# A change to a kernel

A Trainium2 kernel in raw Bass. Each change is traced through the code before it is run; then its result is given, and at the end why.

## The inputs

The reference program's inputs, by name, type and shape:

~~~text
x: float32 [128, 64, 512]
adj: bool [128, 64, 64]
L0_gnn_ln1_g: float32 [512]
L0_gnn_ln1_b: float32 [512]
L0_gnn_ln2_g: float32 [512]
L0_gnn_ln2_b: float32 [512]
L0_gnn_Wq: float32 [512, 512]
L0_gnn_bq: float32 [512]
L0_gnn_Wk: float32 [512, 512]
L0_gnn_bk: float32 [512]
L0_gnn_Wv: float32 [512, 512]
L0_gnn_bv: float32 [512]
L0_gnn_Wo: float32 [512, 512]
L0_gnn_bo: float32 [512]
L0_gnn_W1: float32 [512, 2048]
L0_gnn_b1: float32 [2048]
L0_gnn_W2: float32 [2048, 512]
L0_gnn_b2: float32 [512]
~~~

## The kernel

This version passes the check below. Parts that the changes do not touch are left out, as marked.

~~~python
from contextlib import ExitStack
import concourse.bass as bass
from concourse import mybir
F32 = mybir.dt.float32
F32R = mybir.dt.float32r
U8 = mybir.dt.uint8
ALU = mybir.AluOpType
ACT = mybir.ActivationFunctionType
AX = mybir.AxisListType
P = 128
GRAPHS, NODES, HID = 128, 64, 512
HEADS = 8
HD = HID // HEADS
FF = 4 * HID
TOKENS = GRAPHS * NODES
KC = HID // P
FC = FF // P
TILES = 4
GT = TILES * P
NG = TOKENS // GT
EPS = 1e-5
SCALE = HD ** -0.5
NEG = -1.0e9 / SCALE
UNITS = 3 * KC
ORDER = [("S", 0), ("U", 0), ("U", 1), ("S", 1), ("U", 2), ("P", 0), ("U", 3), ("S", 2), ("O", 0), ("U", 4),
         ("P", 1), ("U", 5), ("S", 3), ("W", 0), ("U", 6), ("O", 1), ("P", 2), ("U", 7), ("W", 1), ("O", 2),
         ("U", 8), ("P", 3), ("U", 9), ("W", 2), ("O", 3), ("U", 10), ("U", 11), ("W", 3)]
FIRST_UNITS = [3 * m + which for which in range(3) for m in range(KC)]
LATE_UNITS = [3 * t + 2 for t in range(TILES)]
LAST_ORDER = [("S", 0), ("L", 2), ("S", 1), ("L", 5), ("P", 0), ("S", 2), ("L", 8), ("O", 0), ("P", 1), ("S", 3),
              ("L", 11), ("O", 1), ("W", 0), ("P", 2), ("W", 1), ("O", 2), ("P", 3), ("M", 0), ("M", 1),
              ("W", 2), ("M", 2), ("M", 3), ("O", 3), ("F", 0), ("W", 3)]
LIN = 4
WCH = 8
PIECES = [(1, 0)] + [p for c in range(1, WCH) for p in ((1, c), (2, c - 1))] + [(2, WCH - 1)]
RAW = 2
BLK = 32
QUADS = P // BLK
HR = 4
LAG = 2
def kinds_of(g):
    if not isinstance(g, int):
        return "SPOWUN"
    return ("SPOW" if g >= 0 else "") + ("U" if 0 <= g + 1 < NG else "") + ("N" if 0 <= g < NG - 2 else "")
def order_of(g):
    if isinstance(g, int) and g < 0:
        return [("U", j) for j in FIRST_UNITS if g == -1] + [("T", k) for k in range(KC)]
    if is_last(g):
        return LAST_ORDER
    late = LATE_UNITS if isinstance(g, int) and g == NG - 2 else []
    return [(k, n) for k, n in ORDER if k in kinds_of(g) and not (k == "U" and n in late)]
def units_through(g, j):
    order = FIRST_UNITS if is_first(g) else list(range(UNITS))
    if is_last(g):
        order = [i for i in order if i not in LATE_UNITS] + LATE_UNITS
    return UNITS * g + order.index(j) + 1
def lin_uses(g):
    return [(g, k, n) for k, n in order_of(g) if k in "UTOWL"]
def ring_place(g, kind, n):
    if isinstance(g, int):
        uses = [u for i in range(-2, g + 1) for u in lin_uses(i)]
        at = uses.index((g, kind, n))
        return at % LIN, uses[at - LIN] if at >= LIN else None
    uses = lin_uses(g)
    at = [u[1:] for u in uses].index((kind, n))
    assert len(uses) % LIN == 0 and len(lin_uses(-2) + lin_uses(-1) + lin_uses(0)) % LIN == 0
    return at % LIN, uses[at - LIN] if at >= LIN else (g - 1, *uses[at - LIN][1:])
def bank_of(g, kind, n):
    return ring_place(g, kind, n)[0]
def wait(eng, sem, value):
    if not isinstance(value, int) or value > 0:
        eng.wait_ge(sem, value)
def is_first(g):
    return isinstance(g, int) and g == 0
def is_last(g):
    return isinstance(g, int) and g == NG - 1
def wait_apart(eng, sem, value, passed):
    wait(eng, sem, value)
    if not isinstance(value, int):
        eng.sem_inc(passed, 1)
def split3(pe, out, lhs, rhs, first, last):
    pe.matmul(out, lhs[1], rhs[0], start=first, stop=False)
    pe.matmul(out, lhs[0], rhs[1], start=False, stop=False)
    return pe.matmul(out, lhs[0], rhs[0], start=False, stop=last)
def adj_layer(nc, x_dram, adj, ln1_g, ln1_b, ln2_g, ln2_b, wq, bq, wk, bk, wv, bv, wo, bo, w1, b1, w2, b2, out_dram):
    x1_dram = nc.dram_tensor("x1_scratch", (TOKENS, HID), F32, kind="Internal").ap()
# ... lines 87 to 91 left out
    with ctx:
        def placer(stack):
            return lambda name, shape, dt=F32: stack.enter_context(nc.sbuf_tensor(name, shape, dt))
        def sem(name):
            return ctx.enter_context(nc.semaphore(name))
        sb = placer(ctx)
        ident = sb("ident", [P, P])
        minus_half = sb("minus_half", [P, TILES])
        cols = sb("cols", [P, 4, KC])
        mlp_cols = sb("mlp_cols", [P, 2, KC])
        b1_cols = sb("b1_cols", [P, FC])
# ... lines 103 to 105 left out
        rstd = sb("rstd", [P, TILES])
        row_max = sb("row_max", [P, HEADS])
        row_sum = sb("row_sum", [P, HEADS])
        row_inv = sb("row_inv", [P, HEADS])
        start = nc.sbuf_base
        with ExitStack() as phase:
            sb = placer(phase)
            wqkv_hi, wqkv_lo = ([sb(f"w{c}_{s}", [P, KC, HID], F32R) for c in "qkv"] for s in ("hi", "lo"))
            nxT_hi = sb("nxT_hi", [P, KC, GT], F32R)
            nxT_lo = sb("nxT_lo", [P, KC, GT], F32R)
            z1T = sb("z1T", [P, KC, GT])
            x = [sb(f"x{i}", [P, TILES, HID]) for i in range(2)]
            qT0 = sb("qT0", [P, KC, GT])
            kT0 = sb("kT0", [P, TILES, KC, 2, 2, NODES])
            v0 = sb("v0", [P, TILES, HID])
            early_end = nc.sbuf_base
            wo_hi, wo_lo = (sb(f"wo_{s}", [P, KC, HID], F32R) for s in ("hi", "lo"))
            xres = sb("xres", [P, 2, HID])
            bv_all = sb("bv_all", [P, HID])
            bo_all = sb("bo_all", [P, HID])
            qT = [qT0, sb("qT1", [P, KC, GT])]
            kT = [kT0, sb("kT1", [P, TILES, KC, 2, 2, NODES])]
            v = [v0, sb("v1", [P, TILES, HID])]
            softmax = sb("softmax", [P, 2, 2, HEADS, NODES])
            scores, expd = softmax[:, 0], softmax[:, 1]
            prob = sb("prob", [P, 2, HEADS, NODES])
            probT = sb("probT", [P, 2, KC, 2, 2, NODES])
            attT_hi = sb("attT_hi", [P, 2, HID], F32R)
            attT_lo = sb("attT_lo", [P, 2, HID], F32R)
            mask = sb("mask", [P, 2, TILES, NODES], U8)
            w_hi, w_lo = wqkv_hi + [wo_hi], wqkv_lo + [wo_lo]
        with ExitStack() as phase:
            sb = placer(phase)
            assert nc.sbuf_base == start
            w1_hi, w1_lo = (sb(f"w1_{s}", [P, KC, FF], F32R) for s in ("hi", "lo"))
            mlp_nxT_hi = sb("mlp_nxT_hi", [P, KC, GT], F32R)
            mlp_nxT_lo = sb("mlp_nxT_lo", [P, KC, GT], F32R)
            z2T = sb("z2T", [P, KC, GT])
            x1_0 = sb("x1_0", [P, TILES, HID])
            zn = sb("zn", [P, TILES, HID])
            raw = sb("raw", [P, RAW, KC * FF // WCH])
            hT = sb("hT", [P, 2, GT])
            assert nc.sbuf_base <= early_end
            w2_hi, w2_lo = (sb(f"w2_{s}", [P, FC, HID], F32R) for s in ("hi", "lo"))
            x1 = [x1_0, sb("x1_1", [P, TILES, HID])]
            hT_hi = sb("hT_hi", [P, HR, GT], F32R)
            hT_lo = sb("hT_lo", [P, HR, GT], F32R)
            b2_all = sb("b2_all", [P, HID])
        with ExitStack() as phase:
            lin = [phase.enter_context(nc.psum_tensor(f"lin{i}", [P, GT], F32)) for i in range(LIN)]
            ps_scores = phase.enter_context(nc.psum_tensor("ps_scores", [P, 2, HEADS, NODES], F32))
            ps_probT = phase.enter_context(nc.psum_tensor("ps_probT", [P, 2, KC, P], F32))
        with ExitStack() as phase:
            ps_out = [phase.enter_context(nc.psum_tensor(f"ps_out{i}", [P, HID], F32)) for i in range(TILES)]
            ps_t = [phase.enter_context(nc.psum_tensor(f"ps_t{i}", [P, GT], F32)) for i in range(2)]
            ps_h = [phase.enter_context(nc.psum_tensor(f"ps_h{i}", [P, GT], F32)) for i in range(2)]
        raw_w = [qT[1][:, :, :], v[1][:, :, :], softmax.rearrange("p s b h n -> p (s b) (h n)"), qT[1][:, :, :]]
        x0_loaded = [sem(f"x0_loaded{t}") for t in range(TILES)]
        x_loaded = [sem(f"x_loaded{i}") for i in range(2)]
        mask_loaded = [sem(f"mask_loaded{i}") for i in range(2)]
        xres_loaded = [sem(f"xres_loaded{i}") for i in range(2)]
        x1_stored = [sem(f"x1_stored{i}") for i in range(2)]
        w_loaded, w_hi_done, w_lo_done = ([sem(f"w{c}_{s}") for c in "qkvo"] for s in ("loaded", "hi_done", "lo_done"))
        cols_loaded, rows_loaded, mlp_cols_loaded = sem("cols_loaded"), sem("rows_loaded"), sem("mlp_cols_loaded")
        filled, ident_done = sem("filled"), sem("ident_done")
        k_zeroed, probT_zeroed = sem("k_zeroed"), sem("probT_zeroed")
        stats_done, moments_done, var_done = sem("stats_done"), sem("moments_done"), sem("var_done")
        rstd_done, zn_done, t_done = sem("rstd_done"), sem("zn_done"), sem("t_done")
        z_transposed = sem("z_transposed")
        nx_done, nx_hi_done, nx_split = sem("nx_done"), sem("nx_hi_done"), sem("nx_split")
        u_done, q_done, k_done, v_done = sem("u_done"), sem("q_done"), sem("k_done"), sem("v_done")
        s_done, neg_filled, masked, max_done = sem("s_done"), sem("neg_filled"), sem("masked"), sem("max_done")
        shifted, exp_done, sum_done, inv_done = sem("shifted"), sem("exp_done"), sem("sum_done"), sem("inv_done")
        prob_done, pt_done, probT_done = sem("prob_done"), sem("pt_done"), sem("probT_done")
        o_done, att_hi_done, att_split = sem("o_done"), sem("att_hi_done"), sem("att_split")
        mask_passed, fill_passed, stats_passed = sem("mask_passed"), sem("fill_passed"), sem("stats_passed")
        proj_done, xres_biased, x1_done = sem("proj_done"), sem("xres_biased"), sem("x1_done")
        x1_loaded = [sem(f"x1_loaded{i}") for i in range(2)]
        out_stored = [sem(f"out_stored{i}") for i in range(2)]
        raw_loaded = [sem(f"raw_loaded{i}") for i in range(RAW)]
        b2_loaded = sem("b2_loaded")
        piece_hi, piece_lo = sem("piece_hi"), sem("piece_lo")
        mlp_stats_done, mlp_moments_done, mlp_var_done = (sem(f"mlp_{s}_done") for s in ("stats", "moments", "var"))
        mlp_rstd_done, mlp_zn_done, mlp_t_done = (sem(f"mlp_{s}_done") for s in ("rstd", "zn", "t"))
        mlp_nx_done, mlp_nx_hi_done, mlp_nx_split = sem("mlp_nx_done"), sem("mlp_nx_hi_done"), sem("mlp_nx_split")
        mlp_stats_passed, zn_passed, first_t_done = sem("mlp_stats_passed"), sem("zn_passed"), sem("first_t_done")
        up_done, gelu_done, h_hi_done = sem("up_done"), sem("gelu_done"), sem("h_hi_done")
        h_split, down_done, tile_summed = sem("h_split"), sem("down_done"), sem("tile_summed")
        x1_biased, out_done = sem("x1_biased"), sem("out_done")
        def piece_views(n):
            which, c = PIECES[n]
            per, rows, source, hi, lo = ((FF // WCH, KC, w1_cols, w1_hi, w1_lo) if which == 1 else
                                         (FC // WCH, FC // WCH, w2_rows, w2_hi, w2_lo))
            cut = slice(c * per, (c + 1) * per)
            cut = (slice(None), slice(None), cut) if which == 1 else (slice(None), cut)
            return raw[:, n % RAW, :].rearrange("p (c n) -> p c n", c=rows), source[cut], hi[cut], lo[cut]
        block = ctx.enter_context(nc.Block())
        @block.sync
        def _(sp):
            def load_x(g, par):
                if isinstance(g, int) and g < 4:
                    wait(sp, t_done, KC * (g - 1))
                else:
                    sp.wait_ge(z_transposed, g - 3)
                sp.dma_start(x[par][:, :, :], x_groups[g]).then_inc(x_loaded[par], 16)
            def load_mask(g, par):
                with nc.allow_non_contiguous_dma(reason="rows of 64 flags"):
                    sp.dma_start(mask[:, par], adj_groups[g]).then_inc(mask_loaded[par], 16)
            def load_xres(g, t):
                wait(sp, x1_stored[t % 2], 16 * (2 * g + t // 2))
                sp.dma_start(xres[:, t % 2], x_tiles[g * TILES + t]).then_inc(xres_loaded[t % 2], 16)
            def store_x1(g, t):
                sp.wait_ge(x1_done, TILES * g + t + 1)
                sp.dma_start(x1_tiles[g * TILES + t], xres[:, t % 2]).then_inc(x1_stored[t % 2], 16)
            def body(g, par):
                if not isinstance(g, int) or g + 3 < NG:
                    load_x(g + 3, 1 - par)
                if "U" in kinds_of(g):
                    load_mask(g + 1, 1 - par)
                load_xres(g, 0)
                load_xres(g, 1)
                if is_last(g):
                    sp.wait_ge(proj_done, TILES * g)
                    load_x1(0, 0)
                    for n in range(RAW):
                        load_piece(n)
                store_x1(g, 0)
                load_xres(g, 2)
                store_x1(g, 1)
                load_xres(g, 3)
                if is_last(g):
                    load_piece(RAW)
                store_x1(g, 2)
                store_x1(g, 3)
            def load_piece(n):
                wait(sp, piece_lo, n - RAW + 1)
                to, source, _, _ = piece_views(n)
                sp.dma_start(to, source).then_inc(raw_loaded[n % RAW], 16)
            def load_x1(g, par):
                wait(sp, out_stored[par], 32 * (g - par) if not isinstance(g, int) else 64 * (g // 2))
                sp.dma_start(x1[par][:, :, :], x1_groups[g]).then_inc(x1_loaded[par], 16)
            def mlp_body(g, par):
                if not isinstance(g, int) or g + 1 < NG:
                    load_x1(g + 1, 1 - par)
                if is_first(g):
                    for n in range(RAW + 2, len(PIECES)):
                        load_piece(n)
                for t in range(TILES):
                    sp.wait_ge(out_done, TILES * g + t + 1)
                    sp.dma_start(out_tiles[g * TILES + t], x1[par][:, t, :]).then_inc(out_stored[par], 16)
# ... lines 256 to 282 left out
        def _(pool):
            pool.memset(ident[:, :], 0.0).then_inc(filled, 1)
            pool.memset(minus_half[:, :], -0.5).then_inc(filled, 1)
            pool.wait_ge(filled, 2)
            pool.affine_select(out=ident[:, :], in_=ident[:, :], compare_op=ALU.not_equal, fill=1.0,
                               base=0, pattern=[[-1, P]], channel_multiplier=1).then_inc(ident_done, 1)
            def rstd_of(g):
                pool.wait_ge(var_done, g + 1)
                pool.tensor_tensor(rstd[:, :], var_eps[:, :], minus_half[:, :], ALU.pow).then_inc(rstd_done, 1)
            def fill_neg(g, t):
                wait_apart(pool, exp_done, TILES * g + t - 1, fill_passed)
                pool.memset(scores[:, t % 2], NEG).then_inc(neg_filled, 1)
            def bias_xres(g, t):
                pool.wait_ge(xres_loaded[t % 2], 16 * (2 * g + t // 2 + 1))
                pool.tensor_tensor(xres[:, t % 2], xres[:, t % 2], bo_all[:, :], ALU.add).then_inc(xres_biased, 1)
            def body(g):
                fill_neg(g, 0)
                fill_neg(g, 1)
                bias_xres(g, 0)
                bias_xres(g, 1)
                fill_neg(g, 2)
                if "N" in kinds_of(g):
                    rstd_of(g + 2)
                fill_neg(g, 3)
                if is_last(g):
                    mlp_rstd(0)
                    split_lo(0)
                    split_lo(1)
                bias_xres(g, 2)
                bias_xres(g, 3)
            def mlp_rstd(g):
                pool.wait_ge(mlp_var_done, g + 1)
                pool.tensor_tensor(rstd[:, :], var_eps[:, :], minus_half[:, :], ALU.pow).then_inc(mlp_rstd_done, 1)
            def bias_x1(g, par, t):
                pool.wait_ge(mlp_zn_done, TILES * g + t + 1)
                pool.tensor_tensor(x1[par][:, t, :], x1[par][:, t, :], b2_all[:, :], ALU.add).then_inc(x1_biased, 1)
            def split_lo(n):
                pool.wait_ge(piece_hi, n + 1)
                source, _, hi, lo = piece_views(n)
                pool.tensor_tensor(lo, source, hi.bitcast(F32), ALU.subtract).then_inc(piece_lo, 1)
            def mlp_ln(g, par):
                mlp_rstd(g)
                for t in range(TILES):
                    bias_x1(g, par, t)
            def zero_kT(par):
                pool.memset(kT[par][:, :, :, :, :, :], 0.0).then_inc(k_zeroed, 1)
            def weight_lo(i, part):
                pool.wait_ge(w_hi_done[i], 1)
                pool.tensor_tensor(w_lo[i][:, part, :], raw_w[i][:, part], w_hi[i][:, part, :].bitcast(F32),
                                   ALU.subtract).then_inc(w_lo_done[i], 1)
            zero_kT(0)
            rstd_of(0)
            weight_lo(0, slice(KC // 2, KC))
            weight_lo(1, slice(0, KC))
            zero_kT(1)
            for par in range(2):
                pool.memset(probT[:, par], 0.0).then_inc(probT_zeroed, 1)
            rstd_of(1)
            pool.wait_ge(rows_loaded, 16 * 2)
            pool.wait_ge(w_lo_done[2], 1)
            body(0)
            with pool.Fori(1, NG - 4, 2) as g:
                body(g)
                body(g + 1)
            for g in range(NG - 3, NG):
                body(g)
            for m in range(FC):
                if m + LAG < len(PIECES):
                    split_lo(m + LAG)
                if m == 3:
                    mlp_rstd(1)
                if m == 7:
                    pool.wait_ge(b2_loaded, 16)
                if 7 <= m < 7 + TILES:
                    bias_x1(0, 0, m - 7)
                if 11 <= m < 11 + TILES:
                    bias_x1(1, 1, m - 11)
            with pool.Fori(1, NG - 2, 2) as g:
                mlp_ln(g + 1, 0)
                mlp_ln(g + 2, 1)
        @block.scalar
        def _(act):
            with nc.allow_non_contiguous_dma(reason="one value per channel"):
                for i, b in enumerate((ln1_g, ln1_b, bq, bk)):
                    act.dma_start(cols[:, i], b.rearrange("(c p) -> p c", p=P)).then_inc(cols_loaded, 16)
            def weight_hi(i):
                act.wait_ge(w_loaded[i], 16)
                act.activation(w_hi[i][:, :, :], raw_w[i], ACT.Copy).then_inc(w_hi_done[i], 1)
            def affine(g, k):
                source = z1T[:, k]
                if isinstance(g, int) and g < 2:
                    source = lin[bank_of(g - 2, "T", k)][:, :]
                    act.wait_ge(t_done, KC * g + k + 1)
                    wait(act, nx_split, KC * (g - 1) + k + 1)
                else:
                    act.wait_ge(z_transposed, g - 1)
                act.activation(z1T[:, k], source, ACT.Identity, scale=cols[:, 0, k:k + 1],
                               bias=cols[:, 1, k:k + 1]).then_inc(nx_done, 1)
            def nx_hi(g, k):
                act.wait_ge(nx_done, KC * g + k + 1)
                act.wait_ge(u_done, UNITS * g)
                act.activation(nxT_hi[:, k], z1T[:, k], ACT.Copy).then_inc(nx_hi_done, 1)
            def take_q(g, par, m, bank):
                act.wait_ge(u_done, units_through(g, 3 * m))
                act.activation(qT[par][:, m, :], lin[bank][:, :], ACT.Identity,
                               bias=cols[:, 2, m:m + 1]).then_inc(q_done, 1)
            def take_k(g, par, m, bank):
                act.wait_ge(u_done, units_through(g, 3 * m + 1))
                for h in range(2):
                    rows = slice(h * HD, (h + 1) * HD)
                    act.activation(kT[par][rows, :, m, :, h, :],
                                   lin[bank][rows, :].rearrange("p (t a n) -> p t a n", a=2, n=NODES), ACT.Identity,
                                   bias=cols[rows, 3, m:m + 1]).then_inc(k_done, 1)
            def exponent(g, t):
                act.wait_ge(shifted, TILES * g + t + 1)
                wait(act, prob_done, TILES * g + t - 1)
                act.activation(expd[:, t % 2], scores[:, t % 2], ACT.Exp, scale=SCALE).then_inc(exp_done, 1)
            def take_probT(g, t):
                act.wait_ge(pt_done, TILES * g + t + 1)
                wait(act, o_done, TILES * g + t - 1)
                for h in range(2):
                    for a in range(2):
                        act.activation(probT[a * NODES:(a + 1) * NODES, t % 2, :, h, a, :],
                                       ps_probT[h * NODES:(h + 1) * NODES, t % 2, :, a * NODES:(a + 1) * NODES],
                                       ACT.Copy).then_inc(probT_done, 1)
            def att_hi(g, t):
                act.wait_ge(o_done, TILES * g + t + 1)
                wait(act, proj_done, TILES * g + t - 1)
                act.activation(attT_hi[:, t % 2], lin[bank_of(g, "O", t)][:, :], ACT.Copy)\
                   .then_inc(att_hi_done, 1)
            def body(g, par):
                def unit(j):
                    if "U" in kinds_of(g):
                        take = take_q if j % 3 == 0 else take_k
                        take(g + 1, 1 - par, j // 3, bank_of(g, "U", j))
                unit(0)
                exponent(g, 0)
                unit(1)
                exponent(g, 1)
                take_probT(g, 0)
                unit(3)
                exponent(g, 2)
                att_hi(g, 0)
                unit(4)
                take_probT(g, 1)
                exponent(g, 3)
                unit(6)
                att_hi(g, 1)
                take_probT(g, 2)
                unit(7)
                att_hi(g, 2)
                take_probT(g, 3)
                unit(9)
                att_hi(g, 3)
                unit(10)
                if "N" in kinds_of(g):
                    for k in range(KC):
                        affine(g + 2, k)
                    for k in range(KC):
                        nx_hi(g + 2, k)
# ... lines 443 to 461 left out
            def split_hi(n):
                act.wait_ge(raw_loaded[n % RAW], 16 * (n // RAW + 1))
                source, _, hi, _ = piece_views(n)
                act.activation(hi, source, ACT.Copy).then_inc(piece_hi, 1)
            def mlp_affine(g, k):
                if is_first(g):
                    act.wait_ge(first_t_done, k + 1)
                else:
                    act.wait_ge(mlp_t_done, g)
                act.activation(z2T[:, k], ps_t[k % 2][:, :] if is_first(g) else z2T[:, k], ACT.Identity,
                               scale=mlp_cols[:, 0, k:k + 1],
                               bias=mlp_cols[:, 1, k:k + 1]).then_inc(mlp_nx_done, 1)
            def mlp_body(g):
                for m in range(FC):
                    n = FC * g + m
                    act.wait_ge(up_done, n + 1)
                    wait(act, h_split, n - 1)
                    act.activation(hT[:, m % 2], ps_h[m % 2][:, :], ACT.Gelu,
                                   bias=b1_cols[:, m:m + 1]).then_inc(gelu_done, 1)
                    if is_first(g) and m == 0:
                        act.wait_ge(proj_done, TILES * NG)
                        act.wait_ge(x1_done, TILES * NG)
                    act.wait_ge(gelu_done, n + 1)
                    wait(act, down_done, n - HR + 1)
                    act.activation(hT_hi[:, m % HR], hT[:, m % 2], ACT.Copy).then_inc(h_hi_done, 1)
                    if is_first(g) and m + LAG < len(PIECES):
# ... lines 488 to 496 left out
            for k in range(KC):
                affine(0, k)
            weight_hi(1)
            act.dma_start(bv_all[:, :], bv.partition_broadcast(P)).then_inc(rows_loaded, 16)
            act.dma_start(bo_all[:, :], bo.partition_broadcast(P)).then_inc(rows_loaded, 16)
            with nc.allow_non_contiguous_dma(reason="one value per channel"):
                for to, b in ((mlp_cols[:, 0], ln2_g), (mlp_cols[:, 1], ln2_b), (b1_cols[:, :], b1)):
                    act.dma_start(to, b.rearrange("(c p) -> p c", p=P)).then_inc(mlp_cols_loaded, 16)
            weight_hi(2)
            for m in range(KC):
                take_q(0, 0, m, bank_of(-1, "U", 3 * m))
            weight_hi(3)
            act.wait_ge(k_zeroed, 1)
            for m in range(KC):
                take_k(0, 0, m, bank_of(-1, "U", 3 * m + 1))
            for k in range(KC):
                affine(1, k)
                nx_hi(1, k)
            for i in range(4):
                act.wait_ge(w_lo_done[i], 2 if i == 0 else 1)
            act.wait_ge(k_zeroed, 2)
            body(0, 0)
            with act.Fori(1, NG - 4, 2) as g:
                body(g, 1)
                body(g + 1, 0)
            for g in range(NG - 3, NG - 1):
                body(g, g % 2)
            last_body(NG - 1)
            mlp_body(0)
            with act.Fori(1, NG - 2, 2) as g:
                mlp_body(g)
                mlp_body(g + 1)
            mlp_body(NG - 1)
        @block.vector
        def _(dve):
            def weight_lo(i, part):
                dve.wait_ge(w_hi_done[i], 1)
                dve.tensor_tensor(w_lo[i][:, part, :], raw_w[i][:, part], w_hi[i][:, part, :].bitcast(F32),
                                  ALU.subtract).then_inc(w_lo_done[i], 1)
            def ln_stats(g, par, t):
                if is_first(g):
                    dve.wait_ge(x0_loaded[t], 16)
                elif t == 0:
                    dve.wait_ge(x_loaded[par], 8 * (g + par))
                dve.bn_stats(stats[:, t, :], x[par][:, t, :]).then_inc(stats_done, 1)
            def ln_var(g):
                wait_apart(dve, stats_done, TILES * (g + 1), stats_passed)
                for t in range(TILES):
                    dve.bn_aggr(moments[:, t, :], stats[:, t, :]).then_inc(moments_done, 1)
                dve.wait_ge(moments_done, TILES * (g + 1))
                dve.tensor_scalar(var_eps[:, :], moments[:, :, 1], EPS, None, ALU.add).then_inc(var_done, 1)
            def ln_norm(g, par, t):
                dve.wait_ge(rstd_done, g + 1)
                dve.tensor_scalar(x[par][:, t, :], x[par][:, t, :], moments[:, t, 0:1], rstd[:, t:t + 1],
                                  ALU.subtract, ALU.mult).then_inc(zn_done, 1)
            def blocks_transposed(to, source, i, j):
                tokens, channels = (slice(q * BLK, (q + 1) * BLK) for q in (i, j))
                return dve.transpose(to[channels, :, :].rearrange("p k (t n) -> p t k n", n=P)[:, :, :, tokens],
                                     source[tokens, :, :].rearrange("p t (k n) -> p t k n", n=P)[:, :, :, channels])
            def ln_transpose(g, par, first, last):
                for n in range(first, last):
                    if n == 0:
                        dve.wait_ge(nx_split, KC * g)
                        wait_apart(dve, zn_done, TILES * (g + 1), zn_passed)
                    ins = blocks_transposed(z1T, x[par], n // QUADS, n % QUADS)
                    if n == QUADS * QUADS - 1:
                        ins.then_inc(z_transposed, 1)
            def nx_lo(g, k):
                if is_first(g):
                    dve.wait_ge(nx_done, KC * g + k + 1)
                    dve.tensor_copy(nxT_hi[:, k], z1T[:, k]).then_inc(nx_hi_done, 1)
                dve.wait_ge(nx_hi_done, KC * g + k + 1)
                dve.tensor_tensor(nxT_lo[:, k], z1T[:, k], nxT_hi[:, k].bitcast(F32),
                                  ALU.subtract).then_inc(nx_split, 1)
            def take_v(g, par, t, bank):
                dve.wait_ge(u_done, units_through(g, 3 * t + 2))
                dve.tensor_tensor(v[par][:, t, :], lin[bank][:, :], bv_all[:, :], ALU.add).then_inc(v_done, 1)
            def mask_and_shift(g, par, t):
                n = TILES * g + t
                if t == 0:
                    dve.wait_ge(mask_loaded[par], 8 * (g - par) + 16)
                dve.wait_ge(neg_filled, n + 1)
                wait_apart(dve, s_done, n + 1, mask_passed)
                flags = mask[:, par, t, :].unsqueeze(1).broadcast_to((P, HEADS, NODES))
                dve.copy_predicated(scores[:, t % 2], flags, ps_scores[:, t % 2]).then_inc(masked, 1)
                dve.wait_ge(masked, n + 1)
                dve.tensor_reduce(row_max[:, :], scores[:, t % 2], AX.X, ALU.max).then_inc(max_done, 1)
                dve.wait_ge(max_done, n + 1)
                dve.tensor_tensor(scores[:, t % 2], scores[:, t % 2],
                                  row_max[:, :].unsqueeze(2).broadcast_to((P, HEADS, NODES)),
                                  ALU.subtract).then_inc(shifted, 1)
            def normalise(g, t):
                n = TILES * g + t
                dve.wait_ge(exp_done, n + 1)
                dve.tensor_reduce(row_sum[:, :], expd[:, t % 2], AX.X, ALU.add).then_inc(sum_done, 1)
                dve.wait_ge(sum_done, n + 1)
                dve.reciprocal(row_inv[:, :], row_sum[:, :]).then_inc(inv_done, 1)
                dve.wait_ge(inv_done, n + 1)
                wait(dve, pt_done, n - 1)
                dve.tensor_tensor(prob[:, t % 2], expd[:, t % 2],
                                  row_inv[:, :].unsqueeze(2).broadcast_to((P, HEADS, NODES)),
                                  ALU.mult).then_inc(prob_done, 1)
            def att_lo(g, t):
                bank = bank_of(g, "O", t)
                n = TILES * g + t
                dve.wait_ge(att_hi_done, n + 1)
                dve.tensor_tensor(attT_lo[:, t % 2], lin[bank][:, :], attT_hi[:, t % 2].bitcast(F32),
                                  ALU.subtract).then_inc(att_split, 1)
            def residual(g, t):
                bank = bank_of(g, "W", t)
                n = TILES * g + t
                dve.wait_ge(proj_done, n + 1)
                dve.wait_ge(xres_biased, n + 1)
                dve.tensor_tensor(xres[:, t % 2], lin[bank][:, :], xres[:, t % 2], ALU.add).then_inc(x1_done, 1)
            def body(g, par):
                def unit_v(t):
                    if ("U", 3 * t + 2) in order_of(g):
                        take_v(g + 1, 1 - par, t, bank_of(g, "U", 3 * t + 2))
                ln = "N" in kinds_of(g)
                mask_and_shift(g, par, 0)
                if ln:
                    ln_stats(g + 2, par, 0)
                    ln_stats(g + 2, par, 1)
                normalise(g, 0)
                mask_and_shift(g, par, 1)
                unit_v(0)
                if ln:
                    ln_stats(g + 2, par, 2)
                    ln_stats(g + 2, par, 3)
                    ln_var(g + 2)
                normalise(g, 1)
                mask_and_shift(g, par, 2)
                att_lo(g, 0)
                if ln:
                    ln_norm(g + 2, par, 0)
                    ln_norm(g + 2, par, 1)
                unit_v(1)
                normalise(g, 2)
                mask_and_shift(g, par, 3)
                residual(g, 0)
                if ln:
                    ln_norm(g + 2, par, 2)
                    ln_norm(g + 2, par, 3)
                att_lo(g, 1)
                normalise(g, 3)
                if ln:
                    ln_transpose(g + 2, par, 0, 4)
                residual(g, 1)
                att_lo(g, 2)
                if ln:
                    ln_transpose(g + 2, par, 4, 5)
                unit_v(2)
                if ln:
                    ln_transpose(g + 2, par, 5, 12)
                residual(g, 2)
                att_lo(g, 3)
                if ln:
                    ln_transpose(g + 2, par, 12, 16)
                unit_v(3)
                if ln:
                    for k in range(KC):
                        nx_lo(g + 2, k)
                residual(g, 3)
            def last_body(g, par):
                def late_v(t):
                    take_v(g, par, t, bank_of(g, "L", 3 * t + 2))
# ... lines 663 to 693 left out
            def mlp_ln_stats(g, par, t):
                if t == 0:
                    dve.wait_ge(x1_loaded[par], 8 * (g - par) + 16)
                dve.bn_stats(stats[:, t, :], x1[par][:, t, :]).then_inc(mlp_stats_done, 1)
            def mlp_ln_var(g):
                wait_apart(dve, mlp_stats_done, TILES * (g + 1), mlp_stats_passed)
                for t in range(TILES):
                    dve.bn_aggr(moments[:, t, :], stats[:, t, :]).then_inc(mlp_moments_done, 1)
                dve.wait_ge(mlp_moments_done, TILES * (g + 1))
                dve.tensor_scalar(var_eps[:, :], moments[:, :, 1], EPS, None, ALU.add).then_inc(mlp_var_done, 1)
            def mlp_ln_norm(g, par, t):
                dve.wait_ge(mlp_rstd_done, g + 1)
                if isinstance(g, int) and g == 1:
                    dve.wait_ge(first_t_done, KC)
                else:
                    wait(dve, mlp_t_done, g - 1)
                dve.tensor_scalar(zn[:, t, :], x1[par][:, t, :], moments[:, t, 0:1], rstd[:, t:t + 1],
                                  ALU.subtract, ALU.mult).then_inc(mlp_zn_done, 1)
            def mlp_transpose(g, n):
                if n == 0:
                    wait(dve, mlp_nx_split, KC * g)
                    wait_apart(dve, mlp_zn_done, TILES * (g + 1), zn_passed)
                ins = blocks_transposed(z2T, zn, n // QUADS, n % QUADS)
                if n == QUADS * QUADS - 1:
                    ins.then_inc(mlp_t_done, 1)
            def mlp_split_nx(g, k):
                dve.wait_ge(mlp_nx_done, KC * g + k + 1)
                wait(dve, up_done, FC * g)
                dve.tensor_copy(mlp_nxT_hi[:, k], z2T[:, k]).then_inc(mlp_nx_hi_done, 1)
                dve.wait_ge(mlp_nx_hi_done, KC * g + k + 1)
                dve.tensor_tensor(mlp_nxT_lo[:, k], z2T[:, k], mlp_nxT_hi[:, k].bitcast(F32),
                                  ALU.subtract).then_inc(mlp_nx_split, 1)
            def mlp_body(g, par):
# ... lines 727 to 745 left out
                for t in range(TILES):
                    if t < TILES - 1:
                        dve.wait_ge(tile_summed, (TILES - 1) * g + t + 1)
                    else:
                        dve.wait_ge(down_done, FC * (g + 1))
                    dve.wait_ge(x1_biased, TILES * g + t + 1)
                    dve.tensor_tensor(x1[par][:, t, :], ps_out[t][:, :], x1[par][:, t, :], ALU.add)\
                       .then_inc(out_done, 1)
            for g in range(2):
# ... lines 755 to 759 left out
                if g == 0:
                    weight_lo(0, slice(0, KC // 2))
                    for k in range(KC):
                        nx_lo(0, k)
                    weight_lo(2, slice(0, KC))
            weight_lo(3, slice(0, KC))
            dve.wait_ge(rows_loaded, 16 * 2)
            for t in range(TILES):
                take_v(0, 0, t, bank_of(-1, "U", 3 * t + 2))
            for k in range(KC):
                nx_lo(1, k)
            dve.wait_ge(w_lo_done[1], 1)
            dve.wait_ge(probT_zeroed, 2)
            body(0, 0)
            with dve.Fori(1, NG - 4, 2) as g:
                body(g, 1)
                body(g + 1, 0)
            for g in range(NG - 3, NG - 1):
                body(g, g % 2)
            last_body(NG - 1, 1)
            mlp_body(0, 0)
            with dve.Fori(1, NG - 2, 2) as g:
                mlp_body(g, 1)
                mlp_body(g + 1, 0)
            mlp_body(NG - 1, 1)
        @block.tensor
        def _(pe):
            def take_bank(g, kind, n):
                bank, last = ring_place(g, kind, n)
                if last is not None:
                    i, kind, n = last
                    which = {"U": (q_done, k_done, v_done)[n % 3], "L": v_done, "T": nx_done, "O": att_split,
                             "W": x1_done}[kind]
                    if kind == "L":
                        pe.wait_ge(v_done, KC * i + n // 3 + 1)
                    elif kind == "U":
                        per = 2 if n % 3 == 1 else 1
                        pe.wait_ge(which, per * (KC * (i + 1) + n // 3 + 1))
                    elif kind == "T":
                        pe.wait_ge(which, KC * (i + 2) + n + 1)
                    else:
                        pe.wait_ge(which, TILES * i + n + 1)
                return lin[bank]
            def transposes(g, par, k, bank):
                pe.wait_ge(zn_done, TILES * (g + 1))
                for t in range(TILES):
                    mm = pe.transpose(bank[:, t * P:(t + 1) * P], x[par][:, t, k * P:(k + 1) * P], ident[:, :])
                mm.then_inc(t_done, 1)
            def unit(g, j, bank):
                m, which = j // 3, j % 3
                if is_first(g) and m == 0:
                    pe.wait_ge(w_lo_done[which], 2 if which == 0 else 1)
                for c in range(KC):
                    if j == 0:
                        pe.wait_ge(nx_split, KC * g + c + 1)
                    nx = (nxT_hi[:, c, :], nxT_lo[:, c, :])
                    if which < 2:
                        lhs = tuple(w[which][:, c, m * P:(m + 1) * P] for w in (w_hi, w_lo))
                        rhs = nx
                    else:
                        lhs = tuple(n[:, m * P:(m + 1) * P] for n in nx)
                        rhs = tuple(w[2][:, c, :] for w in (w_hi, w_lo))
                    mm = split3(pe, bank[:, :], lhs, rhs, c == 0, c == KC - 1)
                mm.then_inc(u_done, 1)
            def score(g, par, t):
                n = TILES * g + t
                if t == 0:
                    pe.wait_ge(q_done, KC * (g + 1))
                    pe.wait_ge(k_done, 2 * KC * (g + 1))
                wait(pe, masked, n - 1)
                for m in range(KC):
                    for a in range(2):
                        mm = pe.matmul(ps_scores[a * NODES:(a + 1) * NODES, t % 2, 2 * m:2 * m + 2, :],
                                       qT[par][:, m, t * P + a * NODES:t * P + (a + 1) * NODES],
                                       kT[par][:, t, m, a, :, :], start=True, stop=True)
                mm.then_inc(s_done, 1)
            def prob_transposes(g, t):
                n = TILES * g + t
                pe.wait_ge(prob_done, n + 1)
                wait(pe, probT_done, 4 * (n - 1))
                for m in range(KC):
                    mm = pe.transpose(ps_probT[:, t % 2, m, :], prob[:, t % 2, 2 * m:2 * m + 2, :], ident[:, :])
                mm.then_inc(pt_done, 1)
            def attend(g, par, t, bank):
                pe.wait_ge(probT_done, 4 * (TILES * g + t + 1))
                if is_last(g):
                    pe.wait_ge(v_done, TILES * g + t + 1)
                elif t == 0:
                    pe.wait_ge(v_done, TILES * (g + 1))
                for h in range(HEADS):
                    rows = slice((h % 2) * HD, (h % 2 + 1) * HD)
                    mm = pe.matmul(bank[rows, (h // 2) * P:(h // 2 + 1) * P], v[par][:, t, h * HD:(h + 1) * HD],
                                   probT[:, t % 2, h // 2, h % 2, :, :], start=True, stop=True)
                mm.then_inc(o_done, 1)
            def project(g, t, bank):
                if is_first(g) and t == 0:
                    pe.wait_ge(w_lo_done[3], 1)
                pe.wait_ge(att_split, TILES * g + t + 1)
                for c in range(KC):
                    mm = split3(pe, bank[:, :], tuple(a[:, t % 2, c * P:(c + 1) * P] for a in (attT_hi, attT_lo)),
                                tuple(w[3][:, c, :] for w in (w_hi, w_lo)), c == 0, c == KC - 1)
                mm.then_inc(proj_done, 1)
            def body(g, par):
                for kind, n in order_of(g):
                    if kind == "S":
                        score(g, par, n)
                    elif kind == "P":
                        prob_transposes(g, n)
                    elif kind == "M":
                        first_transposes(n)
                    elif kind == "F":
                        pe.wait_ge(probT_done, 4 * (TILES * NG - 1))
                        up(0, 0)
                    elif kind == "L":
                        unit(g, n, take_bank(g, "L", n))
                    elif kind == "U":
                        unit(g + 1, n, take_bank(g, "U", n))
                    elif kind == "O":
                        attend(g, par, n, take_bank(g, "O", n))
                    elif kind == "W":
                        project(g, n, take_bank(g, "W", n))
                    else:
                        transposes(g + 2, par, n, take_bank(g, "T", n))
            def first_transposes(k):
                if k == 0:
                    pe.wait_ge(mlp_zn_done, TILES)
                    pe.wait_ge(masked, TILES * NG)
                wait(pe, mlp_nx_done, k - 1)
                for t in range(TILES):
                    mm = pe.transpose(ps_t[k % 2][:, t * P:(t + 1) * P], zn[:, t, k * P:(k + 1) * P], ident[:, :])
                mm.then_inc(first_t_done, 1)
            def up(g, m):
                n = FC * g + m
                wait(pe, gelu_done, n - 1)
                if is_first(g) and m % 2 == 0:
                    pe.wait_ge(piece_lo, PIECES.index((1, m // 2)) + 1)
                for c in range(KC):
                    if m == 0:
                        pe.wait_ge(mlp_nx_split, KC * g + c + 1)
                    mm = split3(pe, ps_h[m % 2][:, :], tuple(w[:, c, m * P:(m + 1) * P] for w in (w1_hi, w1_lo)),
                                (mlp_nxT_hi[:, c, :], mlp_nxT_lo[:, c, :]), c == 0, c == KC - 1)
                mm.then_inc(up_done, 1)
            def down(g, m):
                pe.wait_ge(h_split, FC * g + m + 1)
                if m == 0:
                    wait(pe, out_done, TILES * g)
                if m == 0 and is_first(g):
                    pe.wait_ge(x1_done, TILES * NG)
                if is_first(g) and m % 2 == 0:
                    pe.wait_ge(piece_lo, PIECES.index((2, m // 2)) + 1)
                for t in range(TILES):
                    mm = split3(pe, ps_out[t][:, :], tuple(h[:, m % HR, t * P:(t + 1) * P] for h in (hT_hi, hT_lo)),
                                (w2_hi[:, m, :], w2_lo[:, m, :]), m == 0, m == FC - 1)
                    if m == FC - 1 and t < TILES - 1:
                        mm.then_inc(tile_summed, 1)
                mm.then_inc(down_done, 1)
            def mlp_body(g):
                for m in range(FC):
                    if not (is_first(g) and m == 0):
                        up(g, m)
                    if m >= LAG:
                        down(g, m - LAG)
                for m in range(FC - LAG, FC):
                    down(g, m)
            pe.wait_ge(ident_done, 1)
            for t in range(TILES):
                pe.wait_ge(zn_done, t + 1)
                for k in range(KC):
                    mm = pe.transpose(lin[bank_of(-2, "T", k)][:, t * P:(t + 1) * P], x[0][:, t, k * P:(k + 1) * P],
                                      ident[:, :])
                    if t == TILES - 1:
                        mm.then_inc(t_done, 1)
            body(-1, 1)
            body(0, 0)
# ... lines 934 to 944 left out
_INS = ["x", "adj"] + [f"L0_gnn_{n}" for n in ("ln1_g", "ln1_b", "ln2_g", "ln2_b", "Wq", "bq", "Wk", "bk", "Wv", "bv",
                                               "Wo", "bo", "W1", "b1", "W2", "b2")]
def kernel(**inputs):
# ... lines 948 to 952 left out
    for name in _INS:
# ... lines 954 to 957 left out
        args.append(nc.dram_tensor(f"in_{name}", a.shape, mybir.dt.from_np(a.dtype), kind="ExternalInput").ap())
    out = nc.dram_tensor("out", (TOKENS, HID), F32, kind="ExternalOutput").ap()
# ... lines 960 to 963 left out
~~~

## The check

Each version is built for the chip and then run in the instruction-level simulator with its race detector on. The run must end, and the outputs must be finite and agree with the reference within bounds. A version can fail by a data race, a semaphore race, a deadlock, NaN or inf, wrong values, a read of memory that it has not written, or a refusal by the build. The simulator fills memory that was never written with NaN and refuses most reads of bytes that still belong to an earlier tile.

## Change 1, to the kernel above

~~~diff
--- before.py
+++ after.py
@@ -116,15 +116,16 @@
             z1T = sb("z1T", [P, KC, GT])
             x = [sb(f"x{i}", [P, TILES, HID]) for i in range(2)]
             qT0 = sb("qT0", [P, KC, GT])
-            kT0 = sb("kT0", [P, TILES, KC, 2, 2, NODES])
+            kT0 = sb("kT0", [P, KC, GT])
             v0 = sb("v0", [P, TILES, HID])
+            sb("spare", [P, KC, GT])
             early_end = nc.sbuf_base
             wo_hi, wo_lo = (sb(f"wo_{s}", [P, KC, HID], F32R) for s in ("hi", "lo"))
             xres = sb("xres", [P, 2, HID])
             bv_all = sb("bv_all", [P, HID])
             bo_all = sb("bo_all", [P, HID])
             qT = [qT0, sb("qT1", [P, KC, GT])]
-            kT = [kT0, sb("kT1", [P, TILES, KC, 2, 2, NODES])]
+            kT = [kT0, sb("kT1", [P, KC, GT])]
             v = [v0, sb("v1", [P, TILES, HID])]
             softmax = sb("softmax", [P, 2, 2, HEADS, NODES])
             scores, expd = softmax[:, 0], softmax[:, 1]
@@ -153,7 +154,7 @@
             b2_all = sb("b2_all", [P, HID])
         with ExitStack() as phase:
             lin = [phase.enter_context(nc.psum_tensor(f"lin{i}", [P, GT], F32)) for i in range(LIN)]
-            ps_scores = phase.enter_context(nc.psum_tensor("ps_scores", [P, 2, HEADS, NODES], F32))
+            ps_scores = phase.enter_context(nc.psum_tensor("ps_scores", [P, 2, 2, KC, NODES], F32))
             ps_probT = phase.enter_context(nc.psum_tensor("ps_probT", [P, 2, KC, P], F32))
         with ExitStack() as phase:
             ps_out = [phase.enter_context(nc.psum_tensor(f"ps_out{i}", [P, HID], F32)) for i in range(TILES)]
@@ -168,7 +169,7 @@
         w_loaded, w_hi_done, w_lo_done = ([sem(f"w{c}_{s}") for c in "qkvo"] for s in ("loaded", "hi_done", "lo_done"))
         cols_loaded, rows_loaded, mlp_cols_loaded = sem("cols_loaded"), sem("rows_loaded"), sem("mlp_cols_loaded")
         filled, ident_done = sem("filled"), sem("ident_done")
-        k_zeroed, probT_zeroed = sem("k_zeroed"), sem("probT_zeroed")
+        probT_zeroed = sem("probT_zeroed")
         stats_done, moments_done, var_done = sem("stats_done"), sem("moments_done"), sem("var_done")
         rstd_done, zn_done, t_done = sem("rstd_done"), sem("zn_done"), sem("t_done")
         z_transposed = sem("z_transposed")
@@ -178,6 +179,7 @@
         shifted, exp_done, sum_done, inv_done = sem("shifted"), sem("exp_done"), sem("sum_done"), sem("inv_done")
         prob_done, pt_done, probT_done = sem("prob_done"), sem("pt_done"), sem("probT_done")
         o_done, att_hi_done, att_split = sem("o_done"), sem("att_hi_done"), sem("att_split")
+        score_passed = sem("score_passed")
         mask_passed, fill_passed, stats_passed = sem("mask_passed"), sem("fill_passed"), sem("stats_passed")
         proj_done, xres_biased, x1_done = sem("proj_done"), sem("xres_biased"), sem("x1_done")
         x1_loaded = [sem(f"x1_loaded{i}") for i in range(2)]
@@ -324,17 +326,13 @@
                 mlp_rstd(g)
                 for t in range(TILES):
                     bias_x1(g, par, t)
-            def zero_kT(par):
-                pool.memset(kT[par][:, :, :, :, :, :], 0.0).then_inc(k_zeroed, 1)
             def weight_lo(i, part):
                 pool.wait_ge(w_hi_done[i], 1)
                 pool.tensor_tensor(w_lo[i][:, part, :], raw_w[i][:, part], w_hi[i][:, part, :].bitcast(F32),
                                    ALU.subtract).then_inc(w_lo_done[i], 1)
-            zero_kT(0)
             rstd_of(0)
             weight_lo(0, slice(KC // 2, KC))
             weight_lo(1, slice(0, KC))
-            zero_kT(1)
             for par in range(2):
                 pool.memset(probT[:, par], 0.0).then_inc(probT_zeroed, 1)
             rstd_of(1)
@@ -388,11 +386,8 @@
                                bias=cols[:, 2, m:m + 1]).then_inc(q_done, 1)
             def take_k(g, par, m, bank):
                 act.wait_ge(u_done, units_through(g, 3 * m + 1))
-                for h in range(2):
-                    rows = slice(h * HD, (h + 1) * HD)
-                    act.activation(kT[par][rows, :, m, :, h, :],
-                                   lin[bank][rows, :].rearrange("p (t a n) -> p t a n", a=2, n=NODES), ACT.Identity,
-                                   bias=cols[rows, 3, m:m + 1]).then_inc(k_done, 1)
+                act.activation(kT[par][:, m, :], lin[bank][:, :], ACT.Identity,
+                               bias=cols[:, 3, m:m + 1]).then_inc(k_done, 1)
             def exponent(g, t):
                 act.wait_ge(shifted, TILES * g + t + 1)
                 wait(act, prob_done, TILES * g + t - 1)
@@ -506,7 +501,6 @@
             for m in range(KC):
                 take_q(0, 0, m, bank_of(-1, "U", 3 * m))
             weight_hi(3)
-            act.wait_ge(k_zeroed, 1)
             for m in range(KC):
                 take_k(0, 0, m, bank_of(-1, "U", 3 * m + 1))
             for k in range(KC):
@@ -514,7 +508,6 @@
                 nx_hi(1, k)
             for i in range(4):
                 act.wait_ge(w_lo_done[i], 2 if i == 0 else 1)
-            act.wait_ge(k_zeroed, 2)
             body(0, 0)
             with act.Fori(1, NG - 4, 2) as g:
                 body(g, 1)
@@ -577,8 +570,9 @@
                     dve.wait_ge(mask_loaded[par], 8 * (g - par) + 16)
                 dve.wait_ge(neg_filled, n + 1)
                 wait_apart(dve, s_done, n + 1, mask_passed)
-                flags = mask[:, par, t, :].unsqueeze(1).broadcast_to((P, HEADS, NODES))
-                dve.copy_predicated(scores[:, t % 2], flags, ps_scores[:, t % 2]).then_inc(masked, 1)
+                flags = mask[:, par, t, :].unsqueeze(1).unsqueeze(1).broadcast_to((P, 2, KC, NODES))
+                dve.copy_predicated(scores[:, t % 2].rearrange("p (m h) n -> p h m n", h=2), flags,
+                                    ps_scores[:, :, t % 2]).then_inc(masked, 1)
                 dve.wait_ge(masked, n + 1)
                 dve.tensor_reduce(row_max[:, :], scores[:, t % 2], AX.X, ALU.max).then_inc(max_done, 1)
                 dve.wait_ge(max_done, n + 1)
@@ -793,8 +787,7 @@
                     if kind == "L":
                         pe.wait_ge(v_done, KC * i + n // 3 + 1)
                     elif kind == "U":
-                        per = 2 if n % 3 == 1 else 1
-                        pe.wait_ge(which, per * (KC * (i + 1) + n // 3 + 1))
+                        pe.wait_ge(which, KC * (i + 1) + n // 3 + 1)
                     elif kind == "T":
                         pe.wait_ge(which, KC * (i + 2) + n + 1)
                     else:
@@ -825,13 +818,15 @@
                 n = TILES * g + t
                 if t == 0:
                     pe.wait_ge(q_done, KC * (g + 1))
-                    pe.wait_ge(k_done, 2 * KC * (g + 1))
-                wait(pe, masked, n - 1)
-                for m in range(KC):
-                    for a in range(2):
-                        mm = pe.matmul(ps_scores[a * NODES:(a + 1) * NODES, t % 2, 2 * m:2 * m + 2, :],
-                                       qT[par][:, m, t * P + a * NODES:t * P + (a + 1) * NODES],
-                                       kT[par][:, t, m, a, :, :], start=True, stop=True)
+                    pe.wait_ge(k_done, KC * (g + 1))
+                wait_apart(pe, masked, n, score_passed)
+                for h in range(2):
+                    rows = slice(h * HD, (h + 1) * HD)
+                    for m in range(KC):
+                        for a in range(2):
+                            nodes = slice(t * P + a * NODES, t * P + (a + 1) * NODES)
+                            mm = pe.matmul(ps_scores[a * NODES:(a + 1) * NODES, h, t % 2, m, :],
+                                           qT[par][rows, m, nodes], kT[par][rows, m, nodes], start=True, stop=True)
                 mm.then_inc(s_done, 1)
             def prob_transposes(g, t):
                 n = TILES * g + t
~~~

### Trace

1. The hunks, in order.
- `kT0`, `kT1` shrink from `[P, TILES, KC, 2, 2, NODES]` to `[P, KC, GT]`; an unused `spare` is added before `early_end`.
- `ps_scores` becomes `[P, 2, 2, KC, NODES]`, indexed (h, parity, m, node).
- `k_zeroed` is removed, `score_passed` added.
- Pool: `zero_kT` and both calls go.
- `take_k`: one activation, one `k_done` increment instead of two.
- ScalarE: both `k_zeroed` waits go.
- `mask_and_shift`: 4-D views, source `ps_scores[:, :, t % 2]`.
- `take_bank`: the factor `per` goes.
- `score`: `k_done` count halved, `masked` count raised to n through `wait_apart`, 16 matmuls with K = 64.

2. SBUF layout. Old `kT0` held 4·4·2·2·64·4 B = 16 KiB per partition. New `kT0` is 8 KiB and `spare` 8 KiB, so `early_end` is unchanged and the assert holds. `v0` moves 8 KiB down, and everything after `kT1` moves 8 KiB down.

3. Addresses in KiB from `start`, ignoring alignment.
- Attention: weights 0–48, `nxT_hi` 48, `nxT_lo` 56, `z1T` 64, `x0` 72, `x1` 80, `qT0` 88, `kT0` 96–104, `v0` 104–112, `spare` 112–120.
- Then `wo` 120–136, `xres` 136–140, `bv_all` 140, `bo_all` 142–144, `qT1` 144–152, `kT1` 152–160, `v1` 160–168, `softmax` 168–176, `prob` 176–180, `probT` 180–188, `attT_hi` 188–192, `attT_lo` 192–196, `mask` 196–196.5.
- MLP: `w1` 0–64, `mlp_nxT` 64–80, `z2T` 80, `x1_0` 88, `zn` 96, `raw` 104–112, `hT` 112–116, `w2_hi` 116–148, `w2_lo` 148–180, `x1_1` 180–188, `hT_hi` 188–196, `hT_lo` 196–204, `b2_all` 204–206.

4. Early region. `x1_0` and `zn` still lie over `qT0` and `kT0`. `raw` now lies over `v0` instead of the upper half of `kT0`. Is `v0` still read when `load_piece(0)` writes it? The loads follow `sp.wait_ge(proj_done, TILES * g)` with g = 15, count 60. The last reader of `v0` is `attend(14, 0, 3)`; `project(14, 3)` waits `att_split` 60, which follows `att_hi_done` 60 and `o_done` 60. So the read is complete. `hT` now covers only `spare`.

5. Late region. `x1_1` (180–188) used to cover `softmax` (176–184) and `prob` (184–188); it now covers `probT` exactly. The writer is `load_x1(1, 1)`, first in SyncE's `mlp_body(0, 0)`. Its own wait is `out_stored[1]` at 64·(1 // 2) = 0, which is skipped. SyncE has before it `store_x1(15, 3)`, with `sp.wait_ge(x1_done, 64)`. That count follows `proj_done` 64, `att_split` 64 and `o_done` 64, so the last `attend` has finished reading `probT`, and its wait on `probT_done` 256 covers the writes. The SyncE call sequence is left out; the count of `x1_done` closes the question if the attention bodies precede `mlp_body`, which `load_x1(0, 0)` inside `body(15)` requires.

6. `hT_hi` now covers `attT_hi` and `attT_lo`. The first write stands behind `act.wait_ge(proj_done, TILES * NG)` and `act.wait_ge(x1_done, TILES * NG)`, which cover `project` and `att_lo`. `hT_lo` covers `mask`; its writer is in the left-out `mlp_body` of VectorE, the engine that reads `mask`, and it subtracts `hT_hi`, written only after those waits. `b2_all` now overlaps nothing of the attention phase.

7. `w2_hi` covers `wo`, `xres`, the biases and half of `qT1`, as before. `w2_lo` now covers `v1`, `softmax` and `prob` at shifted offsets. The first w2 piece is `PIECES[2] = (2, 0)`. `split_lo(2)` runs after Pool's `bias_xres(15, 3)` and waits `piece_hi` 3. Piece 2's lo part is 148–152, in `qT1`, unchanged. Its hi part, 116–120, is over `spare`. Piece 4, `(2, 1)`, has hi at 120–124 over `wo_hi`; `split_hi` in `mlp_body` comes after the m = 0 waits for `proj_done` 64. Every later lo write waits on such a `piece_hi`, so it follows all attention work. The calls of `split_hi` for the first pieces are left out.

8. Removed zeroing. `take_k` writes all of `kT[par][:, m, :]`, m = 0..3, so no zero padding is read. The removed waits: `k_zeroed` 1 ordered the memset of `kT0`; `k_zeroed` 2 ordered the memset of `kT1` and, by Pool's order, `weight_lo(1)`. `raw_w` uses `qT[1]`, `v[1]`, `softmax`, never `kT`, and ScalarE keeps `act.wait_ge(w_lo_done[i], ...)` for all four. Nothing is left uncovered.

9. `k_done` counts. Group g's K unit m now gives count 4g + m + 1. `take_bank` for use (i, "U", n) belongs to group i + 1: KC·(i + 1) + n // 3 + 1; for i = −1, n = 1 it is 1; for i = 14, n = 10 it is 64. `score` waits 4(g + 1): 4 for g = 0, 64 for g = 15. Both are reachable and exact. `last_body` on ScalarE is left out; `LAST_ORDER` has only V units. A new write of `kT[1 - par]` follows `u_done` of a unit issued after group g − 1's scores, and the Trainium skill, "TensorE: Matmul & The Clock Gate", states that matmuls complete in program order.

10. PSUM banks. `ps_scores` is 2·2·4·64·4 B = 4 KiB, two banks; h selects the bank, parity the 1 KiB half. Score n writes both banks, and `copy_predicated` n − 1 reads both. Can they collide? `score` now waits `masked` ≥ n, meaning copies 0..n − 1 are complete; copy n waits `s_done` n + 1. Access alternates strictly.

11. Row tiles. h = 0 uses operand partitions 0–63, h = 1 partitions 64–127, for both `qT` and `kT`. The Trainium skill, "PSUM — Partial Sum Buffer", says different row tiles may not write one bank at once, while column tiles may. Here each row tile has its own bank; a = 0, 1 are column tiles at partitions 0 and 64. Across scores the `masked` wait separates writes. Each `start=True` clears bits, not data, and each matmul is single, so the other parity's half keeps its values.

12. Deadlock? S1 waits `masked` 1: mask 0 needs `s_done` 1 and `neg_filled` 1. S2 waits `masked` 2: mask 1 follows `normalise(0)` (`pt_done` n − 1, from the previous group) and `exp_done` 1, whose ScalarE predecessor `unit(0)` needs U0, issued before S1. S3 waits `masked` 3: mask 2 follows `unit_v(0)` (U2, before S2), `ln_var`, and `normalise(1)`, needing `exponent(1)` after `unit(1)`; `fill_neg(2)` needs `exp_done` 1 and `xres` loads 0, 1, dependent on the previous group. S0 of the next group waits on mask 3, which needs S3, O0, U5 and `rstd_of`, all earlier on TensorE. In `LAST_ORDER` the VectorE sequence is left out. For g = 0, n = 0 the wait is skipped. `score_passed` has no waiter.

13. Values. `(m h)` with h = 2 gives head 2m + h; the source index is (h, m, n). Head 2m + h has channels m·128 + h·64 onward, which are `rows` of chunk m. Three free dims on all operands, one PSUM input. The mapping matches.

14. First MLP use of the banks: `ps_t` lies over `ps_scores`, and `first_transposes` waits `masked` 64, unchanged.

15. No fault was found in the printed lines. The riskiest new accesses are the two-bank score writes beside VectorE's reads, closed by `wait_apart(pe, masked, n, score_passed)`, and `x1_1` over `probT`, closed by `sp.wait_ge(x1_done, TILES * g + t + 1)`. The forecast is a pass.

Verdict before the run: it passes the check (chance of passing: 73 in 100).

### Result

The version passed the check. It also gave the right result on a Trainium2 chip.

## Why change 1 passed

A near version failed with a data race:

~~~text
PsumBankConflict: PSUM bank conflict (core 0): PE WRITE(ps_scores) and the earlier PE WRITE(ps_scores) both use PSUM bank 4, partitions 0-31, and nothing orders them: the earlier instruction is PE instruction #183 and engine PE is only synchronized with PE instructions through #160. PSUM collision: two Tensor Engine matmuls from different row tiles (stationary operands at SBUF partitions 0 and 64, tiling mode 64x64) write the same PSUM bank quadrant (partitions 0-63 and 0-63) without ordering. The PE array runs different row tiles of one tiling mode concurrently; on trn2 this is NRT error 1004 (PSUM_COLLISION) at 4 or more fp32 columns per matmul and silently wrong sums at 1-2 columns.
[cut]
~~~

From that version to this one (the hunks that bear on the fault; 7 others are left out):

~~~diff
--- before.py
+++ after.py
@@ -155,5 +155,5 @@
         with ExitStack() as phase:
             lin = [phase.enter_context(nc.psum_tensor(f"lin{i}", [P, GT], F32)) for i in range(LIN)]
-            ps_scores = phase.enter_context(nc.psum_tensor("ps_scores", [P, 2, HEADS, NODES], F32))
+            ps_scores = phase.enter_context(nc.psum_tensor("ps_scores", [P, 2, 2, KC, NODES], F32))
             ps_probT = phase.enter_context(nc.psum_tensor("ps_probT", [P, 2, KC, P], F32))
         with ExitStack() as phase:
@@ -567,6 +571,7 @@
                 dve.wait_ge(neg_filled, n + 1)
                 wait_apart(dve, s_done, n + 1, mask_passed)
-                flags = mask[:, par, t, :].unsqueeze(1).broadcast_to((P, HEADS, NODES))
-                dve.copy_predicated(scores[:, t % 2], flags, ps_scores[:, t % 2]).then_inc(masked, 1)
+                flags = mask[:, par, t, :].unsqueeze(1).unsqueeze(1).broadcast_to((P, 2, KC, NODES))
+                dve.copy_predicated(scores[:, t % 2].rearrange("p (m h) n -> p h m n", h=2), flags,
+                                    ps_scores[:, :, t % 2]).then_inc(masked, 1)
                 dve.wait_ge(masked, n + 1)
                 dve.tensor_reduce(row_max[:, :], scores[:, t % 2], AX.X, ALU.max).then_inc(max_done, 1)
@@ -814,5 +820,5 @@
                     pe.wait_ge(q_done, KC * (g + 1))
                     pe.wait_ge(k_done, KC * (g + 1))
-                wait(pe, masked, n - 1)
+                wait_apart(pe, masked, n, score_passed)
                 for h in range(2):
                     rows = slice(h * HD, (h + 1) * HD)
@@ -820,5 +826,5 @@
                         for a in range(2):
                             nodes = slice(t * P + a * NODES, t * P + (a + 1) * NODES)
-                            mm = pe.matmul(ps_scores[a * NODES:(a + 1) * NODES, t % 2, 2 * m + h, :],
+                            mm = pe.matmul(ps_scores[a * NODES:(a + 1) * NODES, h, t % 2, m, :],
                                            qT[par][rows, m, nodes], kT[par][rows, m, nodes], start=True, stop=True)
                 mm.then_inc(s_done, 1)
~~~

Dropping the zero-padded `kT` cuts each score matmul to K = 64: `rows = slice(h * HD, (h + 1) * HD)` puts the operands at partitions 0–63 for h = 0 and 64–127 for h = 1, two row tiles. The Trainium skill, "PSUM — Partial Sum Buffer", states the rule: different row tiles may not write one bank at once, column tiles may. The original kernel's K = 128 matmuls formed one row tile.

The near version kept `[P, 2, HEADS, NODES]` and wrote `ps_scores[..., t % 2, 2 * m + h, :]`. A parity is 8·64·4 B = 2 KiB, one bank, so both h shared it. Its message names that pair: two PE writes of `ps_scores`, bank 4, stationary operands at partitions 0 and 64, and gives error 1004 on trn2.

Here the shape `[P, 2, 2, KC, NODES]` with the index `h, t % 2, m` gives each h 2·4·64·4 B = 2 KiB, its own bank. Both parities now share each bank, so the old count `n - 1` would let score n write while `copy_predicated` n − 1 reads (not run). `wait_apart(pe, masked, n, score_passed)` closes that, and `copy_predicated` reads `ps_scores[:, :, t % 2]` in matching order.

The trace in hindsight. Steps 11 and 10 decided it: one bank per row tile, and `masked` ≥ n against VectorE's reads.



Step 12 is false in "all earlier on TensorE": `rstd_of` runs on Pool.

Steps 5, 6, 7, 9 and 12 rested on left-out lines (SyncE's call order, VectorE's `mlp_body`, the `split_hi` calls, both `last_body`). The run ended with the race detector silent, which settles those doubts for the check; the chip run separately gave the right result.

To carry over. When a change cuts a matmul's contraction so that operands start at different SBUF partitions, work out which PSUM bank each row tile writes and see that no two share one unordered. After re-indexing PSUM to separate them, recount the waits that relied on a double-buffer half owning its bank.
